# A change to a kernel

A Trainium2 kernel in raw Bass. Each change is traced through the code before it is run; then its result is given, and at the end why.

## The inputs

From the reference program:

~~~python
kernel_name = 'mk_perceiver_d1_seqx_r4_20a85d'
~~~

The reference program's inputs, by name, type and shape:

~~~text
x: float32 [8, 64, 256]
ctx_768: float32 [8, 1601, 192]
mask_BxS2_bk0: bool [8, 1601]
L0_xattn_ln_x_g: float32 [192]
L0_xattn_ln_x_b: float32 [192]
L0_xattn_ln_l_g: float32 [256]
L0_xattn_ln_l_b: float32 [256]
L0_xattn_qn_g: float32 [64]
L0_xattn_kn_g: float32 [64]
L0_xattn_Wq: float32 [256, 256]
L0_xattn_Wkv: float32 [512, 192]
L0_xattn_Wlkv: float32 [512, 256]
L0_xattn_Wo: float32 [256, 256]
L0_xattn_bo: float32 [256]
L0_attn_mu0: float32 [256]
L0_attn_W_x0: float32 [160, 256]
L0_attn_W_x2: float32 [256, 160]
L0_attn_x_bias: float32 [5, 256]
L0_attn_W_r: float32 [128, 256]
L0_attn_W_w1: float32 [64, 256]
L0_attn_W_w2: float32 [128, 64]
L0_attn_b_w2: float32 [128]
L0_attn_W_k: float32 [128, 256]
L0_attn_W_v: float32 [256, 256]
L0_attn_W_g: float32 [256, 256]
L0_attn_bonus: float32 [4, 32]
L0_attn_gn_weight: float32 [256]
L0_attn_gn_bias: float32 [256]
L0_attn_W_o: float32 [256, 256]
L0_ffn_gate_w: float32 [16, 256]
L0_ffn_e_bias: float32 [16]
L0_ffn_gate_proj: float32 [16, 128, 256]
L0_ffn_up_proj: float32 [16, 128, 256]
L0_ffn_down_proj: float32 [16, 256, 128]
L0_ffn_shared_gate_w: float32 [128, 256]
L0_ffn_shared_up_w: float32 [128, 256]
L0_ffn_shared_down_w: float32 [256, 128]
~~~

## The kernel

This version passes the check below. Parts that the changes do not touch are left out, as marked.

~~~python
from contextlib import ExitStack
import numpy as np
import concourse.bass as bass
from concourse import mybir
F32 = mybir.dt.float32
F32R = mybir.dt.float32r
BF16 = mybir.dt.bfloat16
U8 = mybir.dt.uint8
I32 = mybir.dt.int32
ALU = mybir.AluOpType
ACT = mybir.ActivationFunctionType
AX = mybir.AxisListType
P = 128
B, T, D = 8, 64, 256
S, DC = 1601, 192
H, DH = 4, 64
NT = B * T // P
HALF = DC // 2
W = HALF + 1
ROW = DC + 1
# ... lines 21 to 25 left out
NPAIR = H // 2
ROWS = W + 1
NE, INTER, TOPK, TOPG, NGRP = 16, 128, 4, 2, 4
LEVELS = 6
# ... lines 30 to 33 left out
def constants():
# ... lines 35 to 37 left out
    sums = np.zeros((P, LEVELS, P), np.float32)
    pick = np.zeros((P, LEVELS, P // 2), np.int32)
    for lv in range(LEVELS):
# ... lines 41 to 54 left out
def build(nc, a, out):
    x_dram = a["x"].rearrange("b t d -> (b t) d").rearrange("(i p) d -> p i d", p=P)
    out_dram = out.rearrange("b t d -> (b t) d").rearrange("(i p) d -> p i d", p=P)
    with ExitStack() as ctx:
# ... lines 59 to 62 left out
        bank = ctx.enter_context(nc.psum_tensor("bank", [P, 8, 512], F32))
        ps = [bank[:, i, :] for i in range(8)]
# ... lines 65 to 79 left out
        ident = sb("ident", [P, P])
        sums = sb("sums", [P, LEVELS, P])
        pick = sb("pick", [P, LEVELS, P // 2], I32)
# ... lines 83 to 91 left out
        before = sb("before", [P, NE * NE])
# ... lines 93 to 104 left out
        wo = sb("wo", [P, 2, D])
# ... lines 106 to 139 left out
        xn, wkv_raw, wq, wlkv, qk, _ = carve(at_temp, (P, NT, D), (HALF, 2, 2 * D), (P, 2, D), (P, 2, 2 * D), (P, 2, NT, D))
# ... lines 141 to 156 left out
        ysb, olat, yT, diag, mbc, row_max_part, _ = carve(0, (P, NPAIR, ROW), (P, NPAIR, P), (W, 2, NPAIR, P), (P, NPAIR, P), (P, D), (P, D), of=side)
        wt, xpb, fe, _ = carve(0, (65, B * T), (32, B * T), (P, 12, NT, NE), of=side)
# ... lines 159 to 163 left out
        aT, _ = carve(at_mixed, (P, NT, H, P))
        sil0, sil1, inter0, inter1, at_pw = carve(at_mixed, *[(P, B * T)] * 4)
        sil, inter = [sil0, sil1], [inter0, inter1]
        pw, _ = carve(at_pw, (P, 2, NT * NE * NE))
        pw = [pw[:, k].rearrange("p (i a b) -> p i a b", i=NT, a=NE) for k in range(2)]
        *tmix, at = carve(at_tmix, *[(P, B * T)] * 2)
        on, _ = carve(at_tmix - 2 * 2 * B * T, (P, NT, D))
        rblk1, _ = carve(at_tmix, (P, NT, H, P // 2))
        xpa, rT, rkT, ew, vn, sgT, ex, ruk, rblk0, at = carve(
            at, (P, B * T), (P, B * T), (P, B * T), (P, NT, 128), (P, NT, D), (P, 2, B * T), (P, LEVELS, B * T), (P, B * T), (P, NT, H, P // 2))
        rblk = [rblk0, rblk1]
        acc = ex[:, 0:2, :].rearrange("p a (i d) -> p (a i) d", d=D)
# ... lines 176 to 182 left out
        ctx_in = [[sem(f"ctx_in{i}_{k}") for k in range(2)] for i in range(4)]; ctxT_in = [sem(f"ctxT_in{i}") for i in range(2)]; sd_in = [sem(f"sd_in{i}") for i in range(2)]
# ... lines 184 to 203 left out
        res_mm = sem("res_mm"); res_add = sem("res_add")
        d_ready = sem("d_ready"); xx_ready = sem("xx_ready"); xp_mm = sem("xp_mm"); xp_act = sem("xp_act")
        wx2_zero = sem("wx2_zero"); wx2_in = sem("wx2_in"); mu_mm = sem("mu_mm"); mu_use = sem("mu_use"); mixed_even = sem("mixed_even"); mixed_odd = sem("mixed_odd")
        r_mm = sem("r_mm"); r_evac = sem("r_evac"); kk_mm = sem("kk_mm"); kk_evac = sem("kk_evac")
        w1_mm = sem("w1_mm"); w1_act = sem("w1_act"); w2_mm = sem("w2_mm"); w2_act = sem("w2_act")
        v_mm = sem("v_mm"); v_evac = sem("v_evac"); g_mm = sem("g_mm"); g_act = sem("g_act")
        e_mm = sem("e_mm"); e_act = sem("e_act"); ruk_ready = sem("ruk_ready"); dc_mm = sem("dc_mm")
        wv_centred = sem("wv_centred"); r_block = sem("r_block"); dc_evac = sem("dc_evac"); vd_ready = sem("vd_ready"); a_zero = sem("a_zero"); left_ready = sem("left_ready"); right_ready = sem("right_ready"); r_zero = sem("r_zero"); a_mm = sem("a_mm"); a_pick = sem("a_pick")
# ... lines 212 to 247 left out
        def _(sp):
# ... lines 249 to 265 left out
            for dst, src in ((ident[:], a["c_ident"]), (cols[:], a["v_cols"]), (lnx[:], a["v_lnx"])):
# ... lines 267 to 279 left out
            for b in range(B):
# ... lines 281 to 294 left out
                if b == 0:
                    for dst, src in (
                        (wo[:], a["t_Wo"].rearrange("(c p) n -> p c n", p=P)),
# ... lines 298 to 333 left out
        def _(pool):
# ... lines 335 to 353 left out
            def context_scales(b, part):
# ... lines 355 to 360 left out
                then(pool.tensor_scalar(cguard[:, k, of], cve[:, k, of], 1e-16, None, ALU.mult))
                if b and part == 0:
                    pool.wait_ge(sdT_mm, b)
                pool.tensor_tensor(csd[:, of], cve[:, k, of], crs[:, k, of], ALU.mult).then_inc(ctx_ready, 1)
            def mask_bias():
                pool.wait_ge(mask_in_sem, 16)
                pool.tensor_scalar(mask_flat[:], mask_in[:], 1.0, -MASKED, ALU.subtract, ALU.mult).then_inc(mask_ready, 1)
            def latent_rms(half):
                pool.wait_ge(lat_ss, 4 * (half + 1))
                of_half = lambda v: v[:].rearrange("p (j x) -> p j x", j=2)[:, :, 2 * H * half:2 * H * (half + 1)]
                then(pool.tensor_scalar(of_half(qkr), of_half(qkss), 1.0 / DH, 1e-16, ALU.mult, ALU.max))
                pool.tensor_tensor(of_half(qkr), of_half(qkr), neg_half[:, 0:4 * H].rearrange("p (j x) -> p j x", j=2), ALU.pow).then_inc(lat_r, 1)
            def split_rest(n):
                b, g = divmod(n, NG)
                pool.wait_ge(xs_split, n + 1)
                k = 256 if g < NG - 1 else TAIL
                pool.tensor_tensor(xs_low[n % 3][:, :, 0:k], ctxT[b % 2][:, :, 256 * g:256 * g + k], xs_high[n % 3][:, :, 0:k].bitcast(F32), ALU.subtract).then_inc(xs_rest, 1)
            def key_scales(n):
                pool.wait_ge(k_ss, n + 1)
                r, k = shape(n)
                pool.tensor_tensor(kr[0:r, n % 2, 0:k], kg_[0:r, n % 2, 0:k], neg_half[0:r, 0:4 * k].rearrange("p (t h) -> p t h", h=H), ALU.pow).then_inc(k_r, 1)
            mask_bias()
            rstd(0)
            rstd(1)
            then(pool.memset(wx2a[:], 0.0))
            context_scales(0, 0)
            context_scales(0, 1)
            latent_rms(0)
            latent_rms(1)
            split_rest(0)
            split_rest(1)
            for u in range(groups):
                b, g = divmod(u, NG)
                if u + 2 < groups:
                    split_rest(u + 2)
                if g == 2 and b + 1 < B:
                    context_scales(b + 1, 1)
                key_scales(u)
                if g == 0 and b + 1 < B:
                    context_scales(b + 1, 0)
                if u == 0:
                    pool.wait_ge(fold_mm, 4)
                    pool.wait_ge(vlat_mm, 2)
                    pool.wait_ge(lat_nT, 4)
                    for i in (2, 3):
                        last = pool.memset(xh[i][:, :, DC:DC + 1], 1.0)
                    last.then_inc(wx2_zero, 1)
                if u == 6 * NG + 1:
                    rstd(2)
            rstd(3)
            pool.wait_ge(o_evac, 2 * B)
            pool.wait_ge(ln_rstd, 4)
            then(pool.memset(wt[64:65, :], 1.0))
            pool.memset(rblk[0], 0.0).then_inc(r_zero, 1)
            pool.wait_ge(r_zero, 1)
            for k, i in enumerate(ORDER):
                pool.wait_ge(mu_use, 2 * k + 2)
                pool.tensor_tensor(mixed[i][:, 1, :], tmix[1][:], xT[:, 1, :], ALU.add).then_inc(mixed_odd, 1)
                pool.wait_ge(mixed_odd, k + 1)
                if k == 3:
                    pool.wait_ge(r_mm, 1)
                    pool.wait_ge(w1_mm, 1)
                    pool.memset(aT.rearrange("p i h t -> p (i h t)"), 0.0).then_inc(a_zero, 1)
# ... lines 424 to 429 stand in the diff
            pool.tensor_tensor(vd.rearrange("p i (h d) -> p (i h) d", h=H), vn.rearrange("p i (h d) -> p (i h) d", h=H),
                               dcoef[:].rearrange("p i h -> p (i h)").unsqueeze(2).broadcast_to([P, NT * H, DH]), ALU.mult).then_inc(vd_ready, 1)
            def gate_up_low(e):
                pool.wait_ge(gu_high, e + 1)
                pool.tensor_tensor(gu_part[e % 2][1].rearrange("p a b -> p (a b)"), experts[:, e, 0:512], gu_part[e % 2][0].rearrange("p a b -> p (a b)").bitcast(F32), ALU.subtract).then_inc(gu_low, 1)
# ... lines 435 to 450 stand in the diff
                if e + 1 < NE + 1:
                    down_low(e + 1)
        @block.tensor
# ... lines 454 to 459 stand in the diff
            def weight_sums():
                pe.wait_ge(pool_const, 1)
                pe.wait_ge(wkv_scaled, 1)
                for c in range(2):
                    mm(ps[4][0:HALF, :], ones[0:HALF, 0:HALF], wkv[0:HALF, c, :], c == 0, c == 1)
                for c in range(2):
                    last = mm(ps[5][0:1, :], lnx_b[:, c:c + 1], wkv_raw[:, c, :], c == 0, c == 1)
                last.then_inc(wkv_sums, 1)
            def turn_latents():
                pe.wait_ge(ln_out, 2 * NT)
                for i in range(NT):
                    for c in range(2):
                        last = nc.tensor.transpose(ps[c][:, i * P:(i + 1) * P], big[:, i, c * P:(c + 1) * P], ident[:])
                last.then_inc(tok_T, 1)
            def latent_queries(i):
                pe.wait_ge(tok_T_evac, 2)
                pe.wait_ge(lat_in, LATENT)
                to = ps[LATENT_BANK[i]]
                for c in range(2):
                    mm(to[:, 0:D], xT[:, c, i * P:(i + 1) * P], wq[:, c, :], c == 0, c == 1)
                for c in range(2):
                    last = mm(to[:, D:2 * D], xT[:, c, i * P:(i + 1) * P], wlkv[:, c, 0:D], c == 0, c == 1)
                last.then_inc(lat_mm, 1)
            def latent_values(k):
                for i in (2 * k, 2 * k + 1):
                    for c in range(2):
                        last = mm(ps[k][:, (i % 2) * D:(i % 2 + 1) * D], xT[:, c, i * P:(i + 1) * P], wlkv[:, c, D:2 * D], c == 0, c == 1)
                last.then_inc(vlat_mm, 1)
            def turn_queries():
                pe.wait_ge(lat_n, 2)
                for j in range(2):
                    for pair in range(NPAIR):
                        for i in range(NT):
                            last = nc.tensor.transpose(ps[LATENT_BANK[2 * j + pair]][:, i * P:(i + 1) * P], qk[:, j, i, pair * P:(pair + 1) * P], ident[:])
                        last.then_inc(lat_nT, 1)
            def turn_key_weights():
                pe.wait_ge(wkv_ready, 3)
                for pair in range(NPAIR):
                    for c in range(2):
                        last = nc.tensor.transpose(ps[4][:, pair * 194 + c * HALF:pair * 194 + c * HALF + HEIGHT[c]],
                                                   wkv[0:HEIGHT[c], c, pair * P:(pair + 1) * P], ident[0:HEIGHT[c], 0:HEIGHT[c]])
                last.then_inc(wkT_mm, 1)
            def turn_sd(b):
                pe.wait_ge(ctx_ready, 2 * (b + 1))
                if b == 1:
                    pe.wait_ge(ls_evac, 1)
                elif b:
                    pe.wait_ge(mbc_evac, b - 1)
                to = misc if b else ps[5]
                nc.tensor.transpose(to[0:FULL + 1, 0:P], csd[:], ident[:]).then_inc(sdT_mm, 1)
            def fold_queries():
                pe.wait_ge(wkT_evac, 1)
                pe.wait_ge(lat_nT_evac, 1)
                pe.wait_ge(sdT_evac, 1)
                for pair in range(NPAIR):
                    for c in range(2):
                        mm(ps[FOLD_BANK[2 * pair + c]][0:HEIGHT[c], :], wkT[:, pair, c * HALF:c * HALF + HEIGHT[c]], qb[:, pair:pair + 4 * NPAIR:NPAIR, :]).then_inc(fold_mm, 1)
            def refold_queries(b):
# ... lines 518 to 521 left out
                for c in range(2):
                    for pair in range(NPAIR):
                        last = mm(misc[0:HEIGHT[c], (2 * c + pair) * P:(2 * c + pair + 1) * P], wkT[:, pair, c * HALF:c * HALF + HEIGHT[c]], qb[:, b * NPAIR + pair, :])
                last.then_inc(refold_mm, 1)
            def keys(n):
# ... lines 527 to 540 left out
                for i, t in enumerate(tiles(g)):
                    for s, (x_, w_) in enumerate(((xs_high, 0), (xs_low, 0), (xs_high, 1))):
                        for c in range(2):
                            d = DEPTH[c]
                            last = mm(bank[0:rows(t), key_banks(n) + i, :], x_[n % 3][0:d, c, i * P:i * P + rows(t)],
                                      keyq[0:d, c, w_, 0:slot + 1:slot, :], s == 0 and c == 0, s == 2 and c == 1)
                last.then_inc(k_mm, 1)
            def latent_scores(b):
                if b == 0:
                    pe.wait_ge(lat_kT_evac, 1)
                for pair in range(NPAIR):
                    last = mm(spare_bank(b)[lat_rows(b), pair * P:(pair + 1) * P], klT[:, pair, b * T:(b + 1) * T], qb[:, b * NPAIR + pair, :])
                last.then_inc(ls_mm, 1)
            def turn_max(b):
# ... lines 555 to 563 left out
                for pair in range(NPAIR):
                    last = nc.tensor.transpose(misc[:, pair * P:(pair + 1) * P], row_max_part[:, pair * P:(pair + 1) * P], ident[:])
                last.then_inc(maxT_mm, 1)
            def spread_max(b):
                pe.wait_ge(max_diag, b + 1)
                mm(misc[:, 0:D], ones[:], diag[:].rearrange("p j k -> p (j k)")).then_inc(mbc_mm, 1)
            def context_sum(m):
# ... lines 571 to 574 left out
                for t in tiles(g):
                    r = rows(t)
                    for pair in range(NPAIR):
                        last = mm(y_bank[:, pair * D:pair * D + ROW], sn[b % 2][0:r, t, pair * P:(pair + 1) * P], xh[b % 4][0:r, t, :],
                           t == 0 and pair == 0, False, shared=True)
                last.then_inc(y_part, 1)
                if g == NG - 1:
                    for pair in range(NPAIR):
                        last = mm(y_bank[:, pair * D + ROW:pair * D + ROW + 1], lat_tile(b)[:, pair * P:(pair + 1) * P], ones[lat_rows(b), 0:1],
                                  False, pair == NPAIR - 1, shared=True)
                    last.then_inc(y_mm, 1)
            def latent_out(b):
# ... lines 587 to 592 left out
                for pair in range(NPAIR):
                    last = mm(misc[:, pair * P:(pair + 1) * P], lat_tile(b)[:, pair * P:(pair + 1) * P], vlat[lat_rows(b), b // 2, pair * P:(pair + 1) * P])
                last.then_inc(olat_mm, 1)
            def turn_sum(b):
# ... lines 597 to 600 left out
                for c in range(2):
                    for pair in range(NPAIR):
                        last = nc.tensor.transpose(misc[0:HEIGHT[c], (2 * c + pair) * P:(2 * c + pair + 1) * P], ysb[:, pair, c * HALF:c * HALF + HEIGHT[c]], ident[:])
                last.then_inc(yT_mm, 1)
            def head_out(b):
                pe.wait_ge(yT_evac, 2 * (b + 1))
                for pair in range(NPAIR):
                    to = misc[:, pair * P:(pair + 1) * P]
                    v = slice(D + pair * P, D + (pair + 1) * P)
                    mm(to, wkv[0:HALF, 0, v], yT[0:HALF, 0, pair, :], True, False)
                    mm(to, wkv[0:W, 1, v], yT[0:W, 1, pair, :], False, False)
                    last = mm(to, olat[:, pair, :], ident[:], False, True)
                last.then_inc(o_mm, 1)
            def project(i, to):
# ... lines 615 to 617 left out
                for c in range(NPAIR):
                    mm(to, oT[:, c, i * P:(i + 1) * P], wo[:, c, :], c == 0, False)
                last = mm(to, ones_row, bo[:], False, True)
                if i % 2:
                    last.then_inc(res_mm, 1)
            def turn_tokens(k, to):
                pe.wait_ge(ln_out, normed(2 + k))
                for i in (2 * (k % 2), 2 * (k % 2) + 1):
                    for c in range(2):
                        last = nc.tensor.transpose(to[:, c * 2 * P + (i % 2) * P:c * 2 * P + (i % 2 + 1) * P], big[:, i, c * P:(c + 1) * P], ident[:])
                last.then_inc(tok_T, 1)
            def first_rates(half):
                part = slice(half * 2 * P, (half + 1) * 2 * P)
                pe.wait_ge(xx_ready, 2 * (half + 1))
                for c in range(2):
                    mm(ps[2 * half][:, 0:2 * P], wx0[:, c, 0:P], mixed[0][:, c, part], c == 0, c == 1)
                for c in range(2):
                    last = mm(ps[2 * half + 1][0:32, 0:2 * P], wx0[:, c, P:160], mixed[0][:, c, part], c == 0, c == 1)
                last.then_inc(xp_mm, 1)
            weight_sums()
            turn_latents()
            for i in range(NT):
                latent_queries(i)
            turn_key_weights()
            latent_values(0)
            latent_values(1)
            turn_sd(0)
            turn_queries()
            fold_queries()
            for u in range(steps):
                b, g = divmod(u, NG)
                if u < groups:
                    keys(u)
                if g == 0 and b < B:
                    latent_scores(b)
                if g == 0 and 2 <= b <= 5:
                    refold_queries(b + 2)
                if g == 0 and b == 6:
                    project(0, misc[:, 0:D])
                    project(1, misc[:, D:2 * D])
                if g == 0 and b == B:
                    project(2, ps[5][:, 0:D])
                if g == 3 and b + 1 < B:
                    turn_sd(b + 1)
                if g == 5 and 2 <= b <= B + 1:
                    turn_sum(b - 2)
                if g == 6 and 2 <= b <= B + 1:
                    head_out(b - 2)
                if 0 <= u - SUM < groups:
                    context_sum(u - SUM)
                if g == 1 and 1 <= b <= B:
                    turn_max(b - 1)
                if g == 2 and 1 <= b <= B:
                    spread_max(b - 1)
                if g == 3 and 2 <= b <= B + 1:
                    latent_out(b - 2)
                if g == 4 and b == 7:
                    pe.wait_ge(olat_evac, 6)
# ... lines 676 to 682 stand in the diff
                i = ORDER[k]
                for c in range(2):
                    s = 2 * k + c
                    if s >= 4:
                        pe.wait_ge(mu_use, s - 3)
                    if i < 4:
                        mm(ps[s % 4][:], wx2a[:, i, c * P:(c + 1) * P], xpa[:]).then_inc(mu_mm, 1)
                    else:
                        mm(ps[s % 4][:], wx2b[:, c * P:(c + 1) * P], xpb[:]).then_inc(mu_mm, 1)
            def wait_mixed(k):
                pe.wait_ge(mixed_even, k + 1)
                pe.wait_ge(mixed_odd, k + 1)
            pe.wait_ge(wx2_in, 4 * 16)
            rates(0)
            rates(1)
            wait_mixed(0)
            for c in range(2):
                last = mm(ps[5][0:64, :], ww1[:, c, :], mixed[1][:, c, :], c == 0, c == 1)
            last.then_inc(w1_mm, 1)
            rates(2)
            wait_mixed(1)
            for c in range(2):
                last = mm(ps[4][:], wr[:, c, :], mixed[0][:, c, :], c == 0, c == 1)
            last.then_inc(r_mm, 1)
            rates(3)
            pe.wait_ge(w1_act, 1)
            for i in range(NT):
                last = mm(ps[7][:, i * P:(i + 1) * P], wt[:, i * P:(i + 1) * P], ww2[:])
            last.then_inc(w2_mm, 1)
            wait_mixed(2)
            for c in range(2):
                last = mm(ps[6][:], wk[:, c, :], mixed[2][:, c, :], c == 0, c == 1)
            last.then_inc(kk_mm, 1)
            rates(4)
            pe.wait_ge(w2_act, 1)
            pe.wait_ge(r_evac, 1)
            pe.wait_ge(kk_evac, 1)
            for half in range(2):
                first, last_lv = (1, 3) if half == 0 else (3, 6)
                for i in range(NT):
                    s = NT * half + i
                    if s >= 4:
                        pe.wait_ge(e_act, s - 3)
                    mm(ps[4 + s % 4][:, 0:(last_lv - first) * P], ew[:, i, :], sums[:, first:last_lv, :].rearrange("p l n -> p (l n)")).then_inc(e_mm, 1)
            pe.wait_ge(mu_use, 10)
            pe.wait_ge(ruk_ready, 1)
            for i in range(NT):
                last = mm(ps[3][:, 4 * i:4 * i + 4], ruk[:, i * P:(i + 1) * P], headsel[:])
            last.then_inc(dc_mm, 1)
            def values(k):
                wait_mixed(3)
                pe.wait_ge(wv_centred, 1)
                for i in (2 * k, 2 * k + 1):
                    for c in range(2):
                        last = mm(ps[k][:, (i % 2) * D:(i % 2 + 1) * D], mixed[3][:, c, i * P:(i + 1) * P], wv[:, c, :], c == 0, c == 1)
                last.then_inc(v_mm, 1)
            def gates(k):
                wait_mixed(4)
                if k == 1:
                    pe.wait_ge(dc_evac, 1)
                for c in range(2):
                    last = mm(ps[2 + k][:], wg[:, c, k * P:(k + 1) * P], mixed[4][:, c, :], c == 0, c == 1)
                last.then_inc(g_mm, 1)
            def weights(lv):
                if lv == 0:
                    pe.wait_ge(e_act, 2 * NT)
                if lv >= 2:
                    pe.wait_ge(a_pick, lv - 1)
                if lv:
                    pe.wait_ge(left_ready, lv)
                    pe.wait_ge(right_ready, lv)
                else:
                    pe.wait_ge(r_block, 1)
                for i in range(NT):
                    last = mm(ps[4 + 2 * (lv % 2) + i // 2][:, (i % 2) * 2 * P:(i % 2 + 1) * 2 * P], (ex[:, lv, :] if lv else rkT)[:, i * P:(i + 1) * P],
                              rblk[lv % 2][:, i].rearrange("p h q -> p (h q)"))
                last.then_inc(a_mm, 1)
            def own_values(half):
                pe.wait_ge(vd_ready, 1)
                pe.wait_ge(a_pick, LEVELS - 1)
                for i in (2 * half, 2 * half + 1):
                    mm(ps[4 + half][:, (i % 2) * D:(i % 2 + 1) * D], ident[:], vd[:, i, :], i % 2 == 0, False, shared=True)
            def weigh(half):
                pe.wait_ge(a_pick, LEVELS)
                for i in (2 * half, 2 * half + 1):
                    for h in range(H):
                        last = mm(ps[4 + half][:, (i % 2) * D + h * DH:(i % 2) * D + (h + 1) * DH], aT[:, i, h, :], vn[:, i, h * DH:(h + 1) * DH],
                                  False, i % 2 == 1 and h == H - 1, shared=True)
                last.then_inc(av_mm, 1)
            def turn_gated(half):
                pe.wait_ge(o_gated, half + 1)
                for i in (2 * half, 2 * half + 1):
                    for c in range(2):
                        last = nc.tensor.transpose(ps[6 + half][:, c * 2 * P + (i % 2) * P:c * 2 * P + (i % 2 + 1) * P], on[:, i, c * P:(c + 1) * P], ident[:])
                last.then_inc(oT2_mm, 1)
            def project_mixer(half):
                pe.wait_ge(oT2_ready, half + 1)
                pe.wait_ge(g_act, 2)
                for i in (2 * half, 2 * half + 1):
                    for c in range(2):
                        last = mm(ps[2 + half][:, (i % 2) * D:(i % 2 + 1) * D], oT2[:, c, i * P:(i + 1) * P], wo2[:, c, :], c == 0, c == 1)
                last.then_inc(res_mm, 1)
            values(0)
            for lv in range(LEVELS):
                weights(lv)
                if lv == 0:
                    values(1)
                if lv in (1, 2):
                    gates(lv - 1)
            own_values(0)
# ... lines 793 to 802 stand in the diff
                pe.wait_ge(tok_T_evac, 5 + half)
                for i in (2 * half, 2 * half + 1):
                    for c in range(2):
                        last = mm(ps[6][:, i * NE:(i + 1) * NE], xT[:, c, i * P:(i + 1) * P], gatew[:, c, :], c == 0, c == 1)
# ... lines 807 to 812 stand in the diff
            pe.wait_ge(res_add, 4)
            PASSES = ((0, 0), (1, 0), (0, 1))
            def down(e):
                pe.wait_ge(inter_low, e + 1)
                pe.wait_ge(ed_low, e + 1)
                for i in range(NT):
                    if e >= 2 and i % 2 == 0:
                        pe.wait_ge(acc_done, (e - 2) * NT + i + 2)
                    for s, (x_, w_) in enumerate(PASSES):
                        last = mm(ps[4 + 2 * (e % 2) + i // 2][:, (i % 2) * D:(i % 2 + 1) * D], inter_part[x_][:, i * P:(i + 1) * P], down_part[e % 2][w_], s == 0, s == 2)
                    if i % 2:
                        last.then_inc(down_mm, 1)
            for e in range(NE + 1):
                if e >= 2:
                    pe.wait_ge(inter_ready, e - 1)
                pe.wait_ge(gu_low, e + 1)
                for j in range(2):
                    for s, (x_, w_) in enumerate(PASSES):
                        for c in range(2):
                            last = mm(ps[2 * (e % 2) + j][:], gu_part[e % 2][w_][:, j, c * INTER:(c + 1) * INTER], x_part[x_][:, c, :], s == 0 and c == 0, s == 2 and c == 1)
                    last.then_inc(gu_mm, 1)
                if e >= 1:
                    down(e - 1)
            down(NE)
        @block.scalar
        def _(act):
            A = nc.scalar.activation
            def evac_latents():
                act.wait_ge(setup_in, SETUP)
                act.wait_ge(tok_T, 1)
                for c in range(2):
                    A(xT[:, c, :], ps[c][:], ACT.Identity, bias=lnl_b[:, c:c + 1], scale=lnl_g[:, c:c + 1]).then_inc(tok_T_evac, 1)
            def square_latents(i):
                act.wait_ge(lat_mm, i + 1)
                A(kn_sq(i), ps[(2, 3, 6, 7)[i]][:], ACT.Square).then_inc(lat_sq, 1)
            def evac_values(k):
                act.wait_ge(vlat_mm, k + 1)
                A(vlat[:, 2 * k:2 * k + 2, :].rearrange("p i d -> p (i d)"), ps[k][:], ACT.Copy).then_inc(vlat_evac, 1)
            def evac_queries():
                act.wait_ge(qkg_ready, 1)
                for pair in range(NPAIR):
                    act.wait_ge(lat_nT, pair + 1)
                    for h in range(2):
                        part = slice(h * DH, (h + 1) * DH)
                        last = A(qb[part, pair::NPAIR, h * T:(h + 1) * T], ps[2 + pair][part, :].rearrange("p (b t) -> p b t", b=B), ACT.Copy,
                                 scale=qkg[part, 0:1])
                last.then_inc(lat_nT_evac, 1)
            HEIGHT = (HALF, W)
            def fold_high_part(j):
                pair, c = divmod(j, 2)
                act.wait_ge(fold_mm, j + 1)
                A(keyq[0:HEIGHT[c], c, 0, 1:5, pair * P:(pair + 1) * P], ps[FOLD_BANK[j]][0:HEIGHT[c], :].rearrange("p (b q) -> p b q", b=4), ACT.Copy).then_inc(fold_high, 1)
            def refold_high_part(b):
                act.wait_ge(refold_mm, b - 3)
                for c in range(2):
                    last = A(keyq[0:HEIGHT[c], c, 0, b % 4 + 1, :], misc[0:HEIGHT[c], 2 * c * P:2 * (c + 1) * P], ACT.Copy)
                last.then_inc(refold_high, 1)
            def evac_sd(b):
# ... lines 871 to 988 left out
            A(rkT[:], ps[6][:], ACT.Copy).then_inc(kk_evac, 1)
            for s in range(2 * NT):
# ... lines 991 to 994 left out
                A(ex[:, first:last_lv, i * P:(i + 1) * P], ps[4 + s % 4][:, 0:n * P].rearrange("p (l n) -> p l n", l=n), ACT.Exp, scale=-1.0).then_inc(e_act, 1)
# ... lines 996 to 1045 left out
        def _(dve):
# ... lines 1047 to 1060 left out
            def norm_apply(n, src, dst):
                dve.wait_ge(ln_rstd, n + 1)
                for i in range(*NORMS[n]):
                    V.tensor_scalar(dst[:, i, :], src[:, i, :], mv[:, i, 0:1], rs[:, i:i + 1], ALU.subtract, ALU.mult).then_inc(ln_out, 1)
# ... lines 1065 to 1088 left out
            def scale_latents(half):
                dve.wait_ge(lat_r, half + 1)
                for i in (2 * half, 2 * half + 1):
                    for j in range(2):
                        last = V.tensor_tensor(qk[:, j, i, :].rearrange("p (h d) -> p h d", h=H),
                                               ps[(2, 3, 6, 7)[i]][:, j * D:(j + 1) * D].rearrange("p (h d) -> p h d", h=H),
                                               qkr[:, (j * NT + i) * H:(j * NT + i + 1) * H].unsqueeze(2).broadcast_to([P, H, DH]), ALU.mult)
# ... lines 1096 to 1114 left out
            def key_sums(n):
# ... lines 1116 to 1123 left out
                V.scalar_tensor_tensor(kg_[0:r, n % 2, 0:k], kss[0:r, n % 2, 0:k], 1.0 / DH,
                                       cguard[0:r, b % 2, 2 * g:2 * g + k].unsqueeze(2).broadcast_to([r, k, H]), ALU.mult, ALU.max).then_inc(k_ss, 1)
            def norm_scores(n):
# ... lines 1127 to 1131 left out
                V.tensor_tensor(sn[b % 2][0:r, 2 * g:2 * g + k, :].rearrange("p t (h q) -> p t h q", h=H),
                                bank[0:r, key_banks(n):key_banks(n) + k, D:2 * D].rearrange("p t (h q) -> p t h q", h=H),
                                kr[0:r, n % 2, 0:k].unsqueeze(3).broadcast_to([r, k, H, T]), ALU.mult).then_inc(s_norm, 1)
# ... lines 1135 to 1154 left out
            def max_diagonal(b):
                dve.wait_ge(maxT_mm, b + 1)
                then(V.tensor_reduce(qmax[:], misc[:, 0:D].rearrange("p (j k) -> p j k", j=NPAIR), AX.X, ALU.max))
                V.tensor_tensor(diag[:], ident[:].unsqueeze(1).broadcast_to([P, NPAIR, P]), qmax[:].unsqueeze(2).broadcast_to([P, NPAIR, P]), ALU.mult).then_inc(max_diag, 1)
# ... lines 1159 to 1168 left out
            def evac_sum(b):
# ... lines 1170 to 1175 left out
                V.tensor_tensor(ysb[:], y[:, :, 0:ROW], rl[:].unsqueeze(2).broadcast_to([P, NPAIR, ROW]), ALU.mult).then_inc(y_evac, 1)
            def evac_latent_out(b):
# ... lines 1178 to 1180 left out
                V.tensor_tensor(olat[:], misc[:, 0:2 * P].rearrange("p (j d) -> p j d", j=NPAIR), rl[:].unsqueeze(2).broadcast_to([P, NPAIR, P]), ALU.mult).then_inc(olat_evac, 1)
# ... lines 1182 to 1187 left out
            def differences(half):
                dve.wait_ge(tok_T_evac, 3 + half)
                part = slice(half * 2 * P, (half + 1) * 2 * P)
                for c in range(2):
# ... lines 1192 to 1194 left out
                    V.tensor_scalar(dv[:, :, 0:1], xv[:, :, 0:1], -1.0, None, ALU.mult).then_inc(d_ready, 1)
                for c in range(2):
                    dve.wait_ge(d_ready, 2 * half + c + 1)
                    V.scalar_tensor_tensor(mixed[0][:, c, part], delta[:, c, part], mu0[:, c:c + 1], xT[:, c, part], ALU.mult, ALU.add).then_inc(xx_ready, 1)
# ... lines 1199 to 1206 left out
            for c in range(2):
                last = V.tensor_scalar(wkv[0:HALF, c, :], wkv_raw[:, c, :], lnx_g[:, c:c + 1], None, ALU.mult)
            last.then_inc(wkv_scaled, 1)
            V.scalar_tensor_tensor(qkg[:], qg[:], DH ** -0.5, kg[:], ALU.mult, ALU.mult).then_inc(qkg_ready, 1)
# ... lines 1211 to 1217 left out
            for c in range(2):
                last = V.scalar_tensor_tensor(wkv[0:HALF, c, :], ps[4][0:HALF, :], -1.0 / DC, wkv[0:HALF, c, :], ALU.mult, ALU.add)
# ... lines 1220 to 1226 left out
                last = V.tensor_tensor(keyq[0:HEIGHT[c], c, 1, 0, :], wkv[0:HEIGHT[c], c, 0:D], keyq[0:HEIGHT[c], c, 0, 0, :].bitcast(F32), ALU.subtract)
            last.then_inc(wk_split, 1)
            for n in range(2, NG):
                group_stats(n)
            for i in range(NT):
                latent_sums(i)
            scale_latents(0)
            scale_latents(1)
            evac_latent_keys()
            for j in range(4):
                fold_low_part(j)
            for n in range(NG, LEAD):
                group_stats(n)
            for u in range(steps):
                b, g = divmod(u, NG)
                if u == 6 * NG + 1:
                    residual_stats(0, misc)
                if u == 7 * NG + 2:
                    dve.wait_ge(ls_mm, B)
                    norm_apply(2, X, big)
                if g != 2 and 0 <= u - SHIFT < groups:
                    shift_scores(u - SHIFT)
                if u < groups:
                    key_sums(u)
                if g == 2 and 2 <= b <= B + 1:
                    evac_sum(b - 2)
                if g == 3 and 2 <= b <= B + 1:
                    evac_latent_out(b - 2)
                if g == 1 and 1 <= b <= B:
                    max_diagonal(b - 1)
                if g == 2 and 0 <= u - SHIFT < groups:
                    shift_scores(u - SHIFT)
                if u + LEAD < groups:
                    group_stats(u + LEAD)
                if u < groups:
                    norm_scores(u)
                    running_max(u)
                if g == 0 and 2 <= b <= 5:
                    refold_low_part(b + 2)
            differences(0)
            residual_stats(1, ps[5])
            norm_apply(3, X, big)
            differences(1)
            dve.wait_ge(mixer_in, MIXER)
            by_head = lambda v: v[:].rearrange("p c (h d) -> p (c h) d", h=H)
            then(V.tensor_reduce(wv_mean[:, 0, :], by_head(wv), AX.X, ALU.add))
            then(V.tensor_scalar(wv_mean[:, 1, :], wv_mean[:, 0, :], 1.0 / DH, None, ALU.mult))
            V.tensor_tensor(by_head(wv), by_head(wv), wv_mean[:, 1, :].unsqueeze(2).broadcast_to([P, 2 * H, DH]), ALU.subtract).then_inc(wv_centred, 1)
            for k, i in enumerate(ORDER):
                for c in range(2):
                    s = 2 * k + c
                    dve.wait_ge(mu_mm, s + 1)
                    if c == 1 and k:
                        dve.wait_ge(mixed_odd, k)
                    V.scalar_tensor_tensor(tmix[c][:], ps[s % 4][:], xbias[:, c, i:i + 1], delta[:, c, :], ALU.add, ALU.mult).then_inc(mu_use, 1)
                    if c == 1:
                        dve.wait_ge(mu_use, s)
                        V.tensor_tensor(mixed[i][:, 0, :], tmix[0][:], xT[:, 0, :], ALU.add).then_inc(mixed_even, 1)
                        dve.wait_ge(mixed_even, k + 1)
# ... lines 1286 to 1296 stand in the diff
                if lv == 1:
                    dve.wait_ge(r_zero, 2)
                if lv >= 2:
                    dve.wait_ge(a_mm, lv - 1)
                for h in range(H):
                    part = slice(32 * h, 32 * h + 32)
                    right = lambda v: v.rearrange("p (n s m) -> p n s m", s=2, m=1 << lv)[:, :, 1]
                    last = V.tensor_tensor(rblk[lv % 2][part, :, h, :].rearrange("p i (n m) -> p i n m", m=1 << lv),
                                           right(ex[part, lv, :]).rearrange("p (i n) m -> p i n m", i=NT),
                                           right(rT[part]).rearrange("p (i n) m -> p i n m", i=NT), ALU.mult)
                last.then_inc(right_ready, 1)
            def heads(t_, half):
                return t_[:, 2 * half:2 * half + 2, :].rearrange("p i (h d) -> p (i h) d", h=H)
            def pick_weights(lv):
                dve.wait_ge(a_mm, lv + 1)
                if lv:
                    dve.wait_ge(a_pick, lv)
                for k in range(2):
                    last = V.copy_predicated(aT[:, 2 * k:2 * k + 2].rearrange("p i h (n s m) -> p (i h) n s m", s=2, m=1 << lv)[:, :, :, 1, :],
                                             pick[:, lv, :].rearrange("p (n m) -> p n m", m=1 << lv).unsqueeze(1).broadcast_to([P, 2 * H, P // 2 >> lv, 1 << lv]),
                                             ps[4 + 2 * (lv % 2) + k][:].rearrange("p (x n m) -> p x n m", x=2 * H, m=1 << lv))
                last.then_inc(a_pick, 1)
            def variance(half):
                dve.wait_ge(o_sq, half + 1)
                V.tensor_reduce(hs[:, 1, 2 * H * half:2 * H * (half + 1)], heads(big, half), AX.X, ALU.add).then_inc(gn_var, 1)
            def normalise(half):
                part = slice(2 * H * half, 2 * H * (half + 1))
                dve.wait_ge(gn_r, half + 1)
                V.tensor_tensor(heads(on, half), ps[4 + half][:].rearrange("p (x d) -> p x d", d=DH),
                                hs[:, 2, part].unsqueeze(2).broadcast_to([P, 2 * H, DH]), ALU.mult).then_inc(o_gated, 1)
            def gate(half):
                dve.wait_ge(oT2_evac, 2 * (half + 1))
                dve.wait_ge(g_act, 2)
                part = slice(half * 2 * P, (half + 1) * 2 * P)
                V.tensor_tensor(oT2[:, :, part], oT2[:, :, part], sgT[:, :, part], ALU.mult).then_inc(oT2_ready, 1)
            def residual_mixer(half):
                tl = slice(2 * half, 2 * half + 2)
                dve.wait_ge(res_mm, 3 + half)
# ... lines 1335 to 1348 stand in the diff
            normalise(0)
            normalise(1)
            gate(0)
            gate(1)
            residual_mixer(0)
            residual_mixer(1)
            for half in range(2):
                dve.wait_ge(x_high, half + 1)
                part = slice(half * 2 * P, (half + 1) * 2 * P)
                V.tensor_tensor(x_part[1][:, :, part], xT[:, :, part], x_part[0][:, :, part].bitcast(F32), ALU.subtract).then_inc(x_low, 1)
            def gated(e):
                dve.wait_ge(silu, e + 1)
                dve.wait_ge(gu_mm, 2 * e + 2)
                V.tensor_tensor(inter[e % 2][:], sil[e % 2][:], ps[2 * (e % 2) + 1][:], ALU.mult).then_inc(inter_ready, 1)
            def gated_low(e):
                dve.wait_ge(inter_high, e + 1)
                V.tensor_tensor(inter_part[1], inter[e % 2][:], inter_part[0].bitcast(F32), ALU.subtract).then_inc(inter_low, 1)
            def accumulate(e, tls):
                for i in tls:
                    dve.wait_ge(down_mm, 2 * e + i // 2 + 1)
                    if e >= 1:
                        dve.wait_ge(acc_done, NT * (e - 1) + i + 1)
                    y = ps[4 + 2 * (e % 2) + i // 2][:, (i % 2) * D:(i % 2 + 1) * D]
                    if e >= 1:
                        V.scalar_tensor_tensor(acc[:, i, :], y, fe[:, 7, i, e - 1:e], acc[:, i, :], ALU.mult, ALU.add).then_inc(acc_done, 1)
                    else:
                        V.tensor_tensor(acc[:, i, :], acc[:, i, :], y, ALU.add).then_inc(acc_done, 1)
            F = lambda k: fe[:, k]
            flat = lambda k: fe[:, k].rearrange("p i e -> p (i e)")
            dve.wait_ge(gate_exp, 1)
            then(V.tensor_scalar(flat(1), flat(0), 1.0, None, ALU.add))
            then(V.reciprocal(flat(2), flat(1)))
            then(V.tensor_tensor(F(3), F(2), ebias[:].unsqueeze(1).broadcast_to([P, NT, NE]), ALU.add))
            q4 = flat(3).rearrange("p (g e) -> p g e", e=4)
            G = lambda k: fg[:, k].rearrange("p i g -> p (i g)").unsqueeze(2)
            V.tensor_tensor(G(0), q4[:, :, 0:1], q4[:, :, 1:2], ALU.max)
            V.tensor_tensor(G(1), q4[:, :, 0:1], q4[:, :, 1:2], ALU.min)
            V.tensor_tensor(G(2), q4[:, :, 2:3], q4[:, :, 3:4], ALU.max)
            then(V.tensor_tensor(G(3), q4[:, :, 2:3], q4[:, :, 3:4], ALU.min))
            V.tensor_tensor(G(4), G(0), G(2), ALU.max)
            V.tensor_tensor(G(5), G(0), G(2), ALU.min)
            then(V.tensor_tensor(G(6), G(1), G(3), ALU.max))
            then(V.tensor_tensor(G(5), G(5), G(6), ALU.max))
            then(V.tensor_tensor(G(7), G(4), G(5), ALU.add))
            def ranks(src, n, table, w_, dst, between=(lambda: None, lambda: None)):
                other = src.unsqueeze(2).broadcast_to([P, NT, n, n])
                own = src.unsqueeze(3).broadcast_to([P, NT, n, n])
                V.tensor_tensor(w_[0], other, own, ALU.is_gt)
                then(V.tensor_tensor(w_[1], other, own, ALU.is_equal))
                between[0]()
                m_ = lambda k: w_[k].rearrange("p i a b -> p i (a b)")
                then(V.tensor_tensor(m_(1), m_(1), table.unsqueeze(1).broadcast_to([P, NT, n * n]), ALU.mult))
                then(V.tensor_tensor(m_(1), m_(1), m_(0), ALU.add))
                between[1]()
                then(V.tensor_reduce(dst, w_[1].rearrange("p i a b -> p (i a) b"), AX.X, ALU.add))
            gwv = [gw[:, k].rearrange("p i (a b) -> p i a b", a=4) for k in range(2)]
            ranks(fg[:, 7], NGRP, gbefore[:], gwv, fg[:, 0].rearrange("p i g -> p (i g)"))
            then(V.tensor_scalar(fg[:, 1].rearrange("p i g -> p (i g)"), fg[:, 0].rearrange("p i g -> p (i g)"), float(TOPG), None, ALU.is_lt))
            then(V.tensor_tensor(flat(4).rearrange("p (g e) -> p g e", e=4), q4, G(1).broadcast_to([P, NT * NGRP, 4]), ALU.mult))
# ... lines 1408 to 1417 left out
            then(V.scalar_tensor_tensor(flat(6), flat(5), float(TOPK), flat(2), ALU.is_lt, ALU.mult))
# ... lines 1419 to 1421 left out
            then(V.tensor_scalar(hs[:, 0, 12:12 + NT], hs[:, 0, 8:8 + NT], 2.5, None, ALU.mult))
            then(V.tensor_tensor(F(7), F(6), hs[:, 0, 12:12 + NT].unsqueeze(2).broadcast_to([P, NT, NE]), ALU.mult))
# ... lines 1424 to 1464 left out
~~~

## The check

Each version is built for the chip and then run in the instruction-level simulator with its race detector on. The run must end, and the outputs must be finite and agree with the reference within bounds. A version can fail by a data race, a semaphore race, a deadlock, NaN or inf, wrong values, a read of memory that it has not written, or a refusal by the build. The simulator fills memory that was never written with NaN and refuses most reads of bytes that still belong to an earlier tile.

## Change 1, to the kernel above

~~~diff
--- before.py
+++ after.py
@@ -424,6 +424,13 @@
             pool.wait_ge(mixed_even, 5)
             pool.memset(rblk[1], 0.0).then_inc(r_zero, 1)
             pool.wait_ge(r_zero, 2)
+            pool.wait_ge(kk_evac, 1)
+            for lv in range(1, LEVELS):
+                if lv in (1, 3):
+                    pool.wait_ge(e_act, NT * (lv // 3 + 1))
+                left = lambda v: v.rearrange("p (n s m) -> p n s m", s=2, m=1 << lv)[:, :, 0]
+                pool.tensor_tensor(left(ex[:, lv, :]), left(ex[:, lv, :]), left(rkT), ALU.mult).then_inc(left_ready, 1)
+                pool.wait_ge(left_ready, lv)
             pool.wait_ge(dc_evac, 1)
             pool.wait_ge(v_evac, 2)
             pool.wait_ge(tok_T, 3)
@@ -435,16 +442,16 @@
             def down_low(e):
                 pool.wait_ge(ed_high, e + 1)
                 pool.tensor_tensor(down_part[e % 2][1], ed[:, e, :], down_part[e % 2][0].bitcast(F32), ALU.subtract).then_inc(ed_low, 1)
+            gate_up_low(0)
+            gate_up_low(1)
+            down_low(0)
             for h in range(2):
                 pool.wait_ge(gn_var, h + 1)
                 part = slice(2 * H * h, 2 * H * (h + 1))
                 then(pool.tensor_scalar(hs[:, 2, part], hs[:, 1, part], 1.0 / DH, LN_EPS, ALU.mult, ALU.add))
                 pool.tensor_tensor(hs[:, 2, part], hs[:, 2, part], neg_half[:, 0:2 * H], ALU.pow).then_inc(gn_r, 1)
-            gate_up_low(0)
             rstd(4)
-            gate_up_low(1)
             rstd(5)
-            down_low(0)
             for e in range(NE + 1):
                 if e + 2 < NE + 1:
                     gate_up_low(e + 2)
@@ -454,6 +461,9 @@
         def _(pe):
             def mm(out_, l, r, start=True, stop=True, shared=False):
                 return nc.tensor.matmul(out_, l, r, start=start, stop=stop, skip_group_check=shared)
+            def keep_warm(to, n):
+                for _ in range(n):
+                    mm(to[:, 0:2 * P], ident[:], wo[:, 0, :])
             LATENT_BANK = (2, 3, 6, 7)
             HEIGHT = (HALF, W)
             DEPTH = (HALF, ROWS)
@@ -676,7 +686,9 @@
                     turn_tokens(0, misc)
             project(3, ps[5][:, D:2 * D])
             first_rates(0)
+            keep_warm(ps[6], 4)
             turn_tokens(1, ps[4])
+            keep_warm(ps[6], 3)
             first_rates(1)
             pe.wait_ge(xp_act, 4)
             def rates(k):
@@ -793,10 +805,12 @@
             own_values(1)
             weigh(0)
             weigh(1)
+            keep_warm(ps[0], 5)
             turn_gated(0)
             turn_gated(1)
             project_mixer(0)
             project_mixer(1)
+            keep_warm(ps[0], 5)
             pe.wait_ge(v_evac, 2)
             turn_tokens(2, ps[0])
             def router(half):
@@ -807,6 +821,7 @@
                 last.then_inc(gate_mm, 1)
             pe.wait_ge(oT2_evac, 4)
             router(0)
+            keep_warm(ps[3], 2)
             turn_tokens(3, ps[1])
             router(1)
             pe.wait_ge(x_low, 2)
@@ -1286,11 +1301,6 @@
             dve.wait_ge(r_evac, 1)
             dve.wait_ge(kk_evac, 1)
             V.scalar_tensor_tensor(ruk[:], rT[:], bonus[:, 0:1], rkT[:], ALU.mult, ALU.mult).then_inc(ruk_ready, 1)
-            def left_side(lv):
-                if lv == 3:
-                    dve.wait_ge(e_act, 2 * NT)
-                left = lambda v: v.rearrange("p (n s m) -> p n s m", s=2, m=1 << lv)[:, :, 0]
-                V.tensor_tensor(left(ex[:, lv, :]), left(ex[:, lv, :]), left(rkT), ALU.mult).then_inc(left_ready, 1)
             def right_side(lv):
                 if lv in (1, 3):
                     dve.wait_ge(e_act, NT * (lv // 3 + 1))
@@ -1335,14 +1345,11 @@
                 V.tensor_tensor(acc[:, tl, :], X[:, tl, :], ps[2 + half][:].rearrange("p (i d) -> p i d", i=2), ALU.add).then_inc(res_add, 1)
                 dve.wait_ge(res_add, 3 + half)
                 norm_tokens(4 + half, acc, big)
-            dve.wait_ge(e_act, NT)
-            left_side(1)
             right_side(1)
             dve.wait_ge(a_zero, 1)
             for lv in range(LEVELS):
                 pick_weights(lv)
                 if lv + 2 < LEVELS:
-                    left_side(lv + 2)
                     right_side(lv + 2)
             variance(0)
             variance(1)
~~~

### Trace

1. The hunks, in the order of the diff.
 - Pool, 424: adds a wait on `kk_evac` and five products over `ex[:, lv, :]` and `rkT`, incrementing `left_ready`.
 - Pool, 435: `gate_up_low(0)`, `gate_up_low(1)` and `down_low(0)` move ahead of the `gn_var` loop and of `rstd(4)` and `rstd(5)`.
 - PE, 454: defines `keep_warm`, which writes `to[:, 0:256]` from `ident` and `wo[:, 0, :]`.
 - PE, 676: four then three such matmuls into `ps[6]`.
 - PE, 793: five into `ps[0]` before `turn_gated(0)`, five more after `project_mixer(1)`.
 - PE, 807: two into `ps[3]` between `router(0)` and `turn_tokens(3, ps[1])`.
 - DVE, 1286: removes `left_side`.
 - DVE, 1335: removes its calls and `dve.wait_ge(e_act, NT)`.

2. Left products, inputs. For lv=1, Pool waits `e_act` >= 4*(0+1)=4; for lv=3 it waits 4*(1+1)=8. ACT fills levels 1 and 2 in steps s=0..3 and levels 3 to 5 in s=4..7, so lv=2 is covered by 4, and lv=4 and 5 by 8. `rkT` is written by `A(rkT[:], ps[6][:], ACT.Copy).then_inc(kk_evac, 1)`, and Pool waits for it. All operands are in SBUF, which suits GpSimd.

3. Left against right. At lv=1, m=2: left takes columns 0-1 of each four and right takes 2-3. At lv=5, m=32: left takes 0-31 of each 64. DVE's `right_side` reads only the s=1 half of `ex`, so Pool's in-place write is disjoint from it. PE's `weights(lv)` waits for both `left_ready` and `right_ready` >= lv before reading the full row. `left_ready` has one producer reaching 1, 2, 3, 4, 5, with a wait after each.

4. The removed DVE waits. `right_side(1)` holds its own wait of 4 and `right_side(3)` its own wait of 8. `right_side(2)` follows on the same engine. The removed wait protected nothing else printed: `pick_weights(0)` waits on `a_mm` 1, and `weights(0)` waits on `e_act` 8.

5. Could Pool's longer stay block its own producers? The exponent matmuls need `w2_act`, `r_evac`, `kk_evac` and, from s=4, `e_act`. None of these needs `vd_ready`. `mixed_odd` has already reached 5 by then. `weights(0)` and `values(1)` can run, so `v_evac` 2 is reachable. No printed cycle.

6. Later overwrite of `ex[:, 1]` through `acc = ex[:, 0:2, :]`: DVE writes `acc` after `res_mm` 3, which PE posts after `weights(1)`, itself behind `left_ready` 1. That chain orders Pool's product first.

7. The moved splits. `gate_up_low(0)` waits `gu_high` 1 and `down_low(0)` waits `ed_high` 1. Could their producer need `gn_r` first? The lines that increment those semaphores, and the storage of `gu_part` and `down_part`, are left out. Nothing printed makes a cycle or an overlap; this remains open.

8. `keep_warm` operands: `ident` is [128,128], `wo[:, 0, :]` is [128,256] and the output is [128,256], 1024 bytes in one bank. `wo` was already consumed by `project`. Defaults are start and stop, so each is a group by itself. The Trainium skill's page on PSUM states that a first matmul clears the bits of the whole bank, so an open group in the bank would suffer. `ps[6]` has none after `project(3)`, and `ps[0]` has none after `weigh`, which uses `ps[4]` and `ps[5]`.

9. `ps[6]` at the first two places. `project(3)` consumes the batch-7 `oT`, which descends from that batch's scores, sum and head output; consumers of attention banks precede it along that chain. Its exact waits are left out. `first_rates` uses banks 0 to 3, `turn_tokens(1)` uses 4, and `ps[5]` holds the projection. The next `ps[6]` user is `kk_mm` on PE, and the matmul queue is in order.

10. `ps[0]` after `weigh(1)`. Suspicion: `values(0)` left data there, and `pe.wait_ge(v_evac, 2)` comes only after the second warm block. However, `own_values(0)` has waited `vd_ready` 1, and Pool produces that after `pool.wait_ge(v_evac, 2)`. Both value evacuations therefore precede the warm matmuls. The next `ps[0]` write, `turn_tokens(2, ps[0])`, is on PE itself.

11. `ps[3]` between the routers. Its previous writer is `project_mixer(1)`, i=2,3, into `ps[2 + half]` with half=1, giving `res_mm` 4. Its reader is DVE's `residual_mixer(1)`: `V.tensor_tensor(acc[:, tl, :], X[:, tl, :], ps[2 + half][:]..., ALU.add).then_inc(res_add, 1)`, giving `res_add` 4. The question is which PE wait before the two warm matmuls covers that read.

12. PE's waits after `project_mixer(1)`, one at a time. `v_evac` 2 is older. `turn_tokens(2)` waits `ln_out` at `normed(4)`. `oT2_evac` 4 precedes the gating. `router(0)` waits `tok_T_evac` 5+0=5, the evacuation of `turn_tokens(2)`. Counting that semaphore: latents 2, then tokens 0, 1, 2 give 3, 4, 5. So everything rests on norm 4.

13. Norm 4 is issued inside `residual_mixer(0)` by `norm_tokens(4 + half, acc, big)` with half=0. DVE reaches `residual_mixer(1)` only afterwards. Norm 4's completion therefore lies before the `ps[3]` read in DVE's program and says nothing about its end. Norm 5, which does follow it, is awaited only by `turn_tokens(3, ps[1])`, directly after the warm matmuls. The explicit `pe.wait_ge(res_add, 4)` comes later still, before the expert loop writes `ps[2]` and `ps[3]`.

14. Could `tok_T_evac` 5 carry `res_add` 4 through ACT? That ACT code is left out; its job is tiles 0 and 1 from `ps[0]`, and no printed line gives it a need for the second half's sum. On printed evidence, the read of `ps[3][:, 0:256]` by DVE and the write of the same columns by PE are unordered. The Trainium skill's page on PSUM makes a PE write with a VectorE read in one bank and quadrant a collision, so this is a hazard as well as a possible overwrite of `X + ps[3]`.

15. Weighing. The forecast is a data race on `ps[3]`: `keep_warm(ps[3], 2)` against `residual_mixer(1)`. The missing order is structural, even if DVE usually reads early enough. Corrupted tokens would be secondary. The moved splits carry an unseen risk of deadlock that no printed line supports. The left-product move and the `ps[6]` and `ps[0]` writes are expected to hold.

Verdict before the run: it fails with a data race (chance of passing: 13 in 100).

### Result

The version failed with a data race.

~~~text
PsumBankConflict: PSUM bank conflict (core 0): PE WRITE(bank) and the earlier DVE READ(bank) both use PSUM bank 3, partitions 0-31, and nothing orders them: the earlier instruction is DVE instruction #710 and engine PE is only synchronized with DVE instructions through #709.
Prior Instruction I-5142 : DVE TensorTensor wait:S[res_mm]>=4 out=[dt.float32@arena_set+24832:[[28928, 128], [1, 512]]] in=[dt.float32@X_set+512:[[1024, 128], [1, 512]], dt.float32@bank_set+1536:[[4096, 128], [1, 512]]] op=AluOpType.add  update:S[res_add]++1
Current Instruction I-2298 :  PE Matmult out=[dt.float32@bank_set+1536:[[4096, 128], [1, 256]]] in=[dt.float32@wo_set:[[512, 128], [1, 256]], dt.float32@ident_set:[[128, 128], [1, 128]]] start_tensor_calc=True stop_tensor_calc=True tile_size=(128, 128) tile_position=(0, 0) 
~~~

## Trying a fix

Steps 11 to 14 found this fault: DVE #710, waiting `res_mm` 4, is `residual_mixer(1)` reading bank 3, while `keep_warm(ps[3], 2)` is covered only through #709. PE must wait for `res_add` 4 first; changing banks would rest on left-out readers.

~~~diff
--- before.py
+++ after.py
@@ -822,4 +822,5 @@
             pe.wait_ge(oT2_evac, 4)
             router(0)
+            pe.wait_ge(res_add, 4)
             keep_warm(ps[3], 2)
             turn_tokens(3, ps[1])
~~~

The fourth `res_add` increment completes with the read of `ps[3]`, so the wait orders both warm matmuls after it. DVE needs only `res_mm` 4, posted before `router(0)`, so no cycle is added; the same count is awaited before the experts. The warm writes to `ps[6]` and `ps[0]` lie earlier on PE. The remaining risk is a later fault that this one hid, likely around the moved splits and the left-out ACT code. Chance of passing: 91 in 100.

The patched version passed the check.

The run confirms that the added wait lets the whole version pass; the patched version was not run on a chip. It cures the fault: the write follows the read of `ps[3]`. It gives up running these two matmuls beside that add. Placing them after `turn_tokens(3, ps[1])`, behind its wait for norm 5, would also order them. The try's remark that changing banks would rest on left-out readers is too strong for bank 2: its last printed read is the add of `residual_mixer(0)`, which DVE waits for before norm 4, and `turn_tokens(2, ps[0])` already waits for norm 4; that variant was not run. The moved splits and the left products passed with the rest, but no run tested them alone.

## Why change 1 failed

The deciding rule is ordering between engines per bank and 32-partition quadrant, stated by the message and by the Trainium skill's page on PSUM. Before the change, the next write to `ps[3]` stood behind the later `pe.wait_ge(res_add, 4)`. That page reports a hardware error and wrong read data when such accesses overlap, and a write landing first would corrupt the sum. A run on the chip could end with either; this version was not run on a chip.

The trace in hindsight. The forecast was right. Steps 11 to 13 decided it, and they hold.

Step 7 rested on left-out lines for `gu_high`, `ed_high` and the split storage. Step 9 rested on left-out waits before `ps[6]`, and step 14 on left-out ACT code. The failure settles step 14. The patched version keeps the moved splits, the Pool left products and all the warm matmuls, so the simulator accepts them together; chip behaviour was not run. The trace named no second fault, and the runs showed none.

To carry over. When filler matmuls are added to a PSUM bank, find the last access to that bank, read or write, by each other engine on the same quadrants, and check that a PE wait before the filler covers that very access, rather than an instruction issued just ahead of it on that engine's queue.
